# A change to a kernel

A Trainium2 kernel in raw Bass. Each change is traced through the code before it is run; then its result is given, and at the end why.

## The inputs

From the reference program:

~~~python
kernel_name = 'mk_sandwich_d2_jaxref_r8_b5b8ac'
~~~

The reference program's inputs, by name, type and shape:

~~~text
L0_attn_hidden_states: float32 [8, 512, 128]
L0_attn_Wq: float32 [128, 128]
L0_attn_bq: float32 [128]
L0_attn_Wk: float32 [128, 128]
L0_attn_bk: float32 [128]
L0_attn_Wv: float32 [128, 128]
L0_attn_bv: float32 [128]
L0_attn_Wo: float32 [128, 128]
L0_attn_bo: float32 [128]
L0_ffn_wqkv: float32 [2, 128, 1536]
L0_ffn_q_scale: float32 [2, 64]
L0_ffn_k_scale: float32 [2, 64]
L0_ffn_wo: float32 [2, 512, 128]
L0_ffn_ln_g: float32 [2, 128]
L0_ffn_ln_b: float32 [2, 128]
L0_ffn_w1: float32 [2, 128, 682]
L0_ffn_b1: float32 [2, 682]
L0_ffn_w2: float32 [2, 341, 128]
L0_ffn_b2: float32 [2, 128]
L1_attn_Wq: float32 [128, 128]
L1_attn_Wk: float32 [128, 128]
L1_attn_Wv: float32 [128, 128]
L1_attn_Wb: float32 [128, 4]
L1_attn_Wgamma: float32 [128, 4]
L1_attn_rot_logit: float32 [4]
L1_attn_conv_q: float32 [128, 4]
L1_attn_conv_k: float32 [128, 4]
L1_attn_conv_v: float32 [128, 4]
L1_attn_o_norm_w: float32 [32]
L1_attn_Wo: float32 [128, 128]
L1_attn_frac_conv_w: float32 [4, 128, 2]
L1_attn_frac_gate_w: float32 [128, 1]
L1_attn_frac_gate_b: float32 [1]
L1_attn_mixer_norm_w: float32 [128]
L1_ffn_w_gate: int32 [384, 128]
L1_ffn_w_up: int32 [384, 128]
L1_ffn_w_down: int32 [128, 384]
~~~

## The kernel

This version passes the check below. Parts that the changes do not touch are left out, as marked.

~~~python
from contextlib import ExitStack
import numpy as np
import concourse.bass as bass
from concourse import mybir
ALU = mybir.AluOpType
ACT = mybir.ActivationFunctionType
AX = mybir.AxisListType
F32 = mybir.dt.float32
BF16 = mybir.dt.bfloat16
I32 = mybir.dt.int32
P = 128
B, S = 8, 512
NT = S // P
LN_EPS = 1e-5
H0, HD0 = 16, 8
NPAIR = H0 // 2
NGROUP = H0 // 4
Q_PARTS = (0, 0, 1, 1, 0, 2)
K_PARTS = (0, 1, 0, 1, 2, 0)
MAX_ROW = len(Q_PARTS) * HD0
L1, H1, HD1, WIN = 2, 8, 64, 64
INNER = H1 * HD1
HID1 = int(P * 4 * 2 / 3)
HCH = [(c, min(P, HID1 - c)) for c in range(0, HID1, P)]
MASKED = -1e30
H2, HD2, TAPS, CHUNK, DILATIONS = 4, 32, 4, 32, 4
LEVELS = 4
HID3 = 384
HCH3 = HID3 // P
DEQUANT = float(np.float32(1.0 / 127.0))
MAGIC = 0x5F3759DF
class Count:
    def __init__(self, sem):
        self.sem, self.n = sem, 0
def up(count, ins):
    ins.then_inc(count.sem, 1)
    count.n += 1
    return count.n
def link(eng, count, ins):
    up(count, ins)
    eng.wait_ge(count.sem, count.n)
class Signals:
    def __init__(self, nc, ctx, batch=0):
        self.nc, self.ctx, self.batch, self.every = nc, ctx, batch, []
        (self.ln_centred, self.ln_copied, self.ln_squared, self.ln_var, self.ln_diag, self.ln_spread, self.ln_done,
         self.dve) = self.new("ln_centred ln_copied ln_squared ln_var ln_diag ln_spread ln_done dve")
    def new(self, names):
        counts = [Count(self.ctx.enter_context(self.nc.semaphore(f"{n}_{self.batch}"))) for n in names.split()]
        self.every += counts
        return counts
def clear(nc, signals):
    with nc.Block() as block:
        @block.gpsimd
        def _(pool):
            for s in signals:
                for count in s.every:
                    pool.sem_clear(count.sem)
    for s in signals:
        for count in s.every:
            count.n = 0
def in_turn(*programs):
    programs = list(programs)
    while programs:
        programs = [p for p in programs if next(p, "done") != "done"]
class Store:
    pass
def rsqrt_steps(dve, c, v, y, t):
    link(dve, c, dve.tensor_scalar(t.bitcast(I32), v.bitcast(I32), 1, None, ALU.arith_shift_right))
    link(dve, c, dve.tensor_scalar(y.bitcast(I32), t.bitcast(I32), -1.0, float(MAGIC), ALU.mult, ALU.add))
    for _ in range(3):
        link(dve, c, dve.tensor_tensor(t, y, y, ALU.mult))
        link(dve, c, dve.scalar_tensor_tensor(out=t, in0=t, scalar=-0.5, in1=v, op0=ALU.mult, op1=ALU.mult))
        link(dve, c, dve.scalar_tensor_tensor(out=y, in0=t, scalar=1.5, in1=y, op0=ALU.add, op1=ALU.mult))
def rsqrt_of_both(dve, signals, u, v, y, t):
    if u == 1:
        for s in signals:
            dve.wait_ge(s.dve.sem, s.dve.n)
        rsqrt_steps(dve, signals[1].dve, v, y, t)
class Norm:
    def __init__(self, m, signals, u):
        self.m, self.signals, self.s, self.u, b = m, signals, signals[u], u, m.norm_buffers[u]
        self.lnc, self.lnsq, self.diag = b.lnc, b.lnsq, b.diag
        self.var, self.rstd = (a[:, u * NT:(u + 1) * NT] for a in (m.var, m.rstd))
    def inverse_root(self, eps, src):
        m, s, dve = self.m, self.s, self.m.nc.vector
        up(s.dve, dve.tensor_scalar(self.var, src, 1.0, eps, ALU.mult, ALU.add))
        rsqrt_of_both(dve, self.signals, self.u, m.var[:], m.rstd[:], m.tmp[:])
        yield
        for t in range(NT):
            last = dve.tensor_scalar(self.diag[:, t * P:(t + 1) * P], m.ident[:], self.rstd[:, t:t + 1], None,
                                     ALU.mult)
            if t < NT - 1:
                up(s.dve, last)
        return last
# ... lines 95 to 107 left out
    def act(self, n, bank):
        m, s, act, ps = self.m, self.s, self.m.nc.scalar, self.m.ps
        act.wait_ge(s.ln_centred.sem, n + 1)
        if n:
            act.wait_ge(s.ln_done.sem, n)
        act.activation(self.lnc[:], ps[:, bank, :], ACT.Copy).then_inc(s.ln_copied.sem, 1)
        act.activation(self.lnsq[:], ps[:, bank, :], ACT.Square).then_inc(s.ln_squared.sem, 1)
        yield
    def dve(self, n, other, out, eps=LN_EPS):
        m, s, dve, ps = self.m, self.s, self.m.nc.vector, self.m.ps
        dve.wait_ge(s.ln_var.sem, n + 1)
        up(s.ln_diag, (yield from self.inverse_root(eps, ps[:, other, 0:NT])))
        yield
        dve.wait_ge(s.dve.sem, s.dve.n)
        dve.wait_ge(s.ln_spread.sem, n + 1)
        dve.wait_ge(s.ln_copied.sem, n + 1)
        up(s.ln_done, dve.tensor_tensor(out, self.lnc[:], ps[:, other, :], ALU.mult))
        yield
def attention_block(m, ctx):
    nc = m.nc
    sb = lambda name, shape, dt=F32: ctx.enter_context(nc.sbuf_tensor(name, shape, dt))
    signals, buffers = [], []
    for u in range(2):
        s, own = Signals(nc, ctx, u), Store()
        (s.qk_proj, s.v_proj, s.qk_f32, s.v_done, s.parts, s.placed, s.q_stack, s.k_stack, s.s_ready, s.maxed,
         s.m_parts, s.m_turned, s.q_full, s.st_ready, s.exp_done, s.av_done, s.o_copied, s.o_turned, s.att_done,
         s.a_turned, s.a_copied, s.y_ready, s.y_copied) = s.new(
            "qk_proj v_proj qk_f32 v_done parts placed q_stack k_stack s_ready maxed m_parts m_turned q_full "
            "st_ready exp_done av_done o_copied o_turned att_done a_turned a_copied y_ready y_copied")
        own.xn, own.rest, own.y, own.aT = (sb(f"a_{n}{u}", [P, S]) for n in ("xn", "rest", "y", "aT"))
        own.qk = sb(f"a_qk{u}", [P, 2, S])
        own.parts = sb(f"a_parts{u}", [P, 2, 3, S], BF16)
        own.kst, own.qst = sb(f"a_kst{u}", [P, H0, S], BF16), sb(f"a_qst{u}", [P, NPAIR, S], BF16)
        own.va = sb(f"a_va{u}", [P, NT, H0, 32])
        own.negm, own.mrest = sb(f"a_negm{u}", [P, H0, NT]), sb(f"a_mrest{u}", [P, NT, 2])
        own.mx = sb(f"a_mx{u}", [P, 2, NT, P], BF16)
        own.mxv = own.mx[:].rearrange("p r t (a c) -> p r t a c", a=2)
        own.prob = sb(f"a_prob{u}", [P, 4, 2, S])
        own.osb, own.att = sb(f"a_osb{u}", [P, S]), sb(f"a_att{u}", [P, NT, P])
        own.rec = sb(f"a_rec{u}", [P, NT, 4])
        signals.append(s)
        buffers.append(own)
    FIRST = 4
    SCORES = 4 * NT
    def scored_first(n):
        return max(0, (n + 1 - FIRST) * SCORES // (2 * NPAIR - FIRST))
    def scored(k):
        return min(SCORES * (NGROUP - 1), 2 * k + 4 if k else 0)
    with nc.Block() as block:
        @block.vector
        def _(dve):
            for s, o in zip(signals, buffers):
                link(dve, s.dve, dve.memset(o.va[:], 0.0))
                up(s.dve, dve.memset(o.va[:, :, :, HD0:HD0 + 1], 1.0))
        @block.gpsimd
        def _(pool):
            for s, o in zip(signals, buffers):
                up(s.q_stack, pool.memset(o.kst[:], 0.0))
                up(s.k_stack, pool.memset(o.mx[:], 0.0))
    clear(nc, signals)
    with nc.Fori(0, B // 2, 1) as b:
        x_pair = m.x[:, bass.ts(b, 2 * S)]
        with nc.Block() as block:
            @block.tensor
            def _(pe):
                def program(u):
# ... lines 174 to 184 left out
                    def place(n):
                        p, which = n // 2, n % 2
                        pe.wait_ge(s.parts.sem, which + 1)
                        if p:
                            pe.wait_ge((s.k_stack if which else s.q_stack).sem, p * (1 + which))
                        for part in range(3):
                            last = pe.matmul(ps[:, k0 + 2 + which, :], m.sel[:, which, p, part, :],
                                             o.parts[:, which, part, :], start=part == 0, stop=part == 2)
                        up(s.placed, last)
                        yield
                    def scores(g, i):
                        h, qt = 4 * g + i // 4, i % 4
                        n = 16 * g + i
                        pe.wait_ge(s.q_stack.sem, h // 2 + 1)
                        pe.wait_ge(s.k_stack.sem, h + 1)
                        if n >= 2:
                            pe.wait_ge(s.maxed.sem, n - 1)
                        elif n == 0:
                            pe.wait_ge(s.v_done.sem, 1)
                        if i == 0 and g:
                            pe.wait_ge(s.q_full.sem, 2 * g)
                        if i == 0 and g >= 3:
                            pe.wait_ge(s.att_done.sem, g - 2)
                        up(s.s_ready, pe.matmul(ps[:, k0 + n % 2, :], o.qst[:, h // 2, qt * P:(qt + 1) * P], o.kst[:, h, :],
                                                start=True, stop=True))
                        yield
                    def turn_max(g):
                        pe.wait_ge(s.m_parts.sem, g + 1)
                        for r in range(2):
                            for t in range(NT):
                                last = pe.matmul(ps[:, k0 + r, t * P:(t + 1) * P], o.mx[:, r, t, :], m.ident_bf[:],
                                                 start=True, stop=True)
                            up(s.m_turned, last)
                            yield
                    def scores_t(g, i, k2):
# ... lines 220 to 222 left out
                        if n == 0:
                            pe.wait_ge(s.q_stack.sem, NPAIR)
                            pe.wait_ge(s.k_stack.sem, H0)
                        else:
                            pe.wait_ge(s.exp_done.sem, n)
# ... lines 228 to 231 left out
                    def weigh(c):
                        g, kp = c // 2, c % 2
                        pe.wait_ge(s.exp_done.sem, 8 * (c + 1))
                        if kp == 0 and g:
                            pe.wait_ge(s.o_copied.sem, g)
                        for k2 in range(2):
                            for j in range(4):
                                last = pe.matmul(ps[32 * j:32 * j + 32, k0 + 3, :], o.va[:, 2 * kp + k2, 4 * g + j, :],
                                                 o.prob[:, j, k2, :], start=kp == 0 and k2 == 0,
                                                 stop=kp == 1 and k2 == 1)
                            if k2 == 1:
                                up(s.av_done, last)
                            yield
                    def products(g, i):
                        yield from scores_t(g, i, 0)
                        if i % 4 == 0 and 2 * g + i // 4 > 0:
                            yield from weigh(2 * g + i // 4 - 1)
                        yield from scores_t(g, i, 1)
                    def turn_out(g):
                        pe.wait_ge(s.o_copied.sem, g + 1)
                        pe.wait_ge(s.maxed.sem, SCORES * min(g + 3, NGROUP))
                        pe.wait_ge(s.q_full.sem, 2 * min(g + 3, NGROUP))
                        if g:
                            pe.wait_ge(s.att_done.sem, g)
                        for t in range(NT):
                            last = pe.transpose(ps[:, k0, t * P:(t + 1) * P], o.osb[:, t * P:(t + 1) * P], m.ident[:])
                        up(s.o_turned, last)
                        yield
                    for n in range(2 * NPAIR):
                        yield from place(n)
                        for i in range(scored_first(n - 1), scored_first(n)):
                            yield from scores(0, i)
                    yield from turn_max(0)
                    for g in range(NGROUP):
                        for i in range(8):
                            others = products(g, i)
                            for n in range(scored(8 * g + i), scored(8 * g + i + 1)):
                                next(others, None)
                                yield
                                yield from scores(1 + n // SCORES, n % SCORES)
                                if n % SCORES == SCORES - 1:
                                    yield from turn_max(1 + n // SCORES)
                            yield from others
                            if i == 5 and g:
                                yield from turn_out(g - 1)
                    yield from weigh(2 * NGROUP - 1)
                    yield from turn_out(NGROUP - 1)
                    pe.wait_ge(s.att_done.sem, NGROUP)
                    for t in range(NT):
                        last = pe.transpose(ps[:, k0, t * P:(t + 1) * P], o.att[:, t, :], m.ident[:])
                    up(s.a_turned, last)
                    yield
                    pe.wait_ge(s.a_copied.sem, 1)
                    up(s.y_ready, pe.matmul(ps[:, k0 + 1, :], m.wo[:], o.aT[:], start=True, stop=True))
                    yield
                    pe.wait_ge(s.y_copied.sem, 1)
                    yield from norm.pe(1, o.y[:], k0 + 2, k0 + 3)
                in_turn(program(0), program(1))
            @block.scalar
            def _(act):
                def program(u):
                    s, o, ps, norm, k0 = signals[u], buffers[u], m.ps, Norm(m, signals, u), 4 * u
                    yield from norm.act(0, k0)
                    act.wait_ge(s.qk_proj.sem, 1)
                    act.activation(o.qk[:, 0, :], ps[:, k0 + 2, :], ACT.Identity, bias=m.bq_scaled[:, 0:1],
                                   scale=HD0 ** -0.5).then_inc(s.qk_f32.sem, 1)
# ... lines 298 to 311 left out
                    for c in range(2 * NGROUP):
                        for j in range(4):
                            if j == 0 and c:
                                act.wait_ge(s.av_done.sem, c)
                            for k2 in range(2):
# ... lines 317 to 319 left out
                                yield
                        if c % 2 == 0 and c:
                            if c > 2:
                                act.wait_ge(s.o_turned.sem, c // 2 - 1)
# ... lines 324 to 338 left out
            def _(dve):
                def program(u):
# ... lines 341 to 343 left out
                    for t in range(NT):
                        last = dve.tensor_tensor(o.va[:, t, :, 0:HD0],
                                                 ps[:, k0, t * P:(t + 1) * P].rearrange("p (h d) -> p h d", h=H0),
                                                 m.bv[:].rearrange("p (h d) -> p h d", h=H0), ALU.add)
                        if t < NT - 1:
                            up(s.dve, last)
                    up(s.v_done, last)
                    yield
                    for w in range(2):
                        dve.wait_ge(s.qk_f32.sem, w + 1)
                        if w:
                            dve.wait_ge(s.parts.sem, 1)
                        link(dve, s.dve, dve.tensor_copy(o.parts[:, w, 0, :], o.qk[:, w, :]))
                        link(dve, s.dve, dve.tensor_tensor(o.rest[:], o.qk[:, w, :], o.parts[:, w, 0, :], ALU.subtract))
                        link(dve, s.dve, dve.tensor_copy(o.parts[:, w, 1, :], o.rest[:]))
                        up(s.parts, dve.tensor_tensor(o.parts[:, w, 2, :], o.rest[:], o.parts[:, w, 1, :], ALU.subtract))
                        yield
                    def maxima(g, i):
                        n = 16 * g + i
                        dve.wait_ge(s.s_ready.sem, n + 1)
                        up(s.maxed, dve.tensor_reduce(o.negm[:, 4 * g + i // 4, i % 4:i % 4 + 1], ps[:, k0 + n % 2, :], AX.X,
                                                      ALU.max, negate=True))
                        yield
                    def full_q(g):
                        dve.wait_ge(s.maxed.sem, 16 * (g + 1))
                        if g:
                            dve.wait_ge(s.m_turned.sem, 2 * g)
                        for r in range(2):
                            neg = o.negm[:, 4 * g + 2 * r:4 * g + 2 * r + 2, :].rearrange("p a t -> p t a")
                            link(dve, s.dve, dve.tensor_copy(o.mxv[:, r, :, :, MAX_ROW], neg))
                            link(dve, s.dve, dve.tensor_tensor(o.mrest[:], neg, o.mxv[:, r, :, :, MAX_ROW],
                                                               ALU.subtract))
                            link(dve, s.dve, dve.tensor_copy(o.mxv[:, r, :, :, MAX_ROW + 1], o.mrest[:]))
                            last = dve.tensor_tensor(o.mxv[:, r, :, :, MAX_ROW + 2], o.mrest[:],
                                                     o.mxv[:, r, :, :, MAX_ROW + 1], ALU.subtract)
                            if r == 0:
                                link(dve, s.dve, last)
                        up(s.m_parts, last)
                        yield
                        for r in range(2):
                            p = 2 * g + r
                            dve.wait_ge(s.m_turned.sem, p + 1)
                            up(s.q_full, dve.tensor_tensor(o.qst[:, p, :], o.qst[:, p, :], ps[:, k0 + r, :], ALU.add))
                            yield
                    def finish(g):
                        dve.wait_ge(s.o_turned.sem, g + 1)
                        out = ps[:, k0, :].rearrange("p (t j c) -> p t j c", t=NT, j=4)
                        link(dve, s.dve, dve.reciprocal(o.rec[:], out[:, :, :, HD0]))
                        up(s.att_done, dve.tensor_tensor(
                            o.att[:, :, 32 * g:32 * g + 32].rearrange("p t (j d) -> p t j d", j=4),
                            out[:, :, :, 0:HD0], o.rec[:].unsqueeze(3).to_broadcast([P, NT, 4, HD0]), ALU.mult))
                        yield
                    for n in range(2 * NPAIR):
                        for i in range(scored_first(n - 1), scored_first(n)):
                            yield from maxima(0, i)
                    yield from full_q(0)
                    for g in range(NGROUP):
                        for i in range(8):
                            for n in range(scored(8 * g + i), scored(8 * g + i + 1)):
                                yield from maxima(1 + n // SCORES, n % SCORES)
                                if n % SCORES == SCORES - 1:
                                    yield from full_q(1 + n // SCORES)
                            if i == 5 and g:
                                yield from finish(g - 1)
                    yield from finish(NGROUP - 1)
                    yield from norm.dve(1, k0 + 3, o.y[:])
                    dve.wait_ge(s.ln_done.sem, 2)
                    x_b = x_pair[:, u * S:(u + 1) * S]
                    up(s.dve, dve.tensor_tensor(x_b, x_b, o.y[:], ALU.add))
                in_turn(program(0), program(1))
        clear(nc, signals)
def local_block(m, ctx):
    nc = m.nc
    sb = lambda name, shape, dt=F32: ctx.enter_context(nc.sbuf_tensor(name, shape, dt))
    ssq, rn, rn_t = (sb(f"b_{n}", [P, 2, NT, 2, H1]) for n in ("ssq", "rn", "rn_t"))
    signals, buffers = [], []
    for u in range(2):
        s, own = Signals(nc, ctx, u), Store()
        (s.act, s.shifted, s.qkv_ready, s.q_raw, s.k_raw, s.v_raw, s.squared, s.summed, s.factors, s.k_scaled,
         s.swapped, s.rotated, s.q_turned, s.k_turned, s.q_t, s.k_t, s.scores_ready, s.neg_max, s.exp_done,
         s.own_turned, s.past_turned, s.own_kept, s.past_kept, s.p_scaled, s.o_ready, s.o_t, s.res_ready,
         s.stream, s.ga_ready, s.gelu_done, s.h_done, s.down_ready) = s.new(
            "act shifted qkv_ready q_raw k_raw v_raw squared summed factors k_scaled swapped rotated q_turned k_turned "
            "q_t k_t scores_ready neg_max exp_done own_turned past_turned own_kept past_kept p_scaled "
            "o_ready o_t res_ready stream ga_ready gelu_done h_done down_ready")
        signals.append(s)
        own.y, own.hT, own.hn = (sb(f"b_{n}{u}", [P, S]) for n in ("y", "hT", "hn"))
        own.raw, own.v = sb(f"b_raw{u}", [P, NT, 2, INNER]), sb(f"b_v{u}", [P, NT, INNER])
        own.ssq, own.rn = (a[:, u, :, :, :] for a in (ssq, rn))
        own.rq = sb(f"b_rq{u}", [P, NT, H1])
        own.rot = sb(f"b_rot{u}", [P, 2, INNER])
        own.qT, own.kT = sb(f"b_qT{u}", [P, 4, P]), sb(f"b_kT{u}", [P, H1, S])
        own.prob, own.pT = sb(f"b_prob{u}", [P, H1, 2 * P]), sb(f"b_pT{u}", [P, 2, 8, P])
        own.nmax, own.rden = sb(f"b_nmax{u}", [P, H1]), sb(f"b_rden{u}", [P, H1])
        own.nbias, own.den = sb(f"b_nbias{u}", [P, 2, H1]), sb(f"b_den{u}", [P, 2, H1])
        n = m.norm_buffers[u]
        own.swap = n.both
        own.sq = own.pT[:].rearrange("p f c k -> p (f c k)")[:, 0:2 * INNER].rearrange("p (j c) -> p j c", j=2)
        own.gel = own.rot
        own.oT = own.raw[:].rearrange("p t j (c k) -> p t j c k", c=4)[:, :, 0, :, :]
        own.hm = own.v
# ... lines 445 to 447 left out
        def _(dve):
            for s, o in zip(signals, buffers):
                up(s.dve, dve.memset(o.kT[:], 0.0))
                up(s.dve, dve.memset(o.prob[:], 0.0))
                up(s.dve, dve.memset(o.hT[:], 0.0))
    clear(nc, signals)
    with nc.Fori(0, B // 2, 1) as b:
        x_pair = m.x[:, bass.ts(b, 2 * S)]
        with nc.Block() as block:
# ... lines 457 to 492 left out
                        def scores(t, f):
                            n = NT * l + t
                            lo = P if t == 0 else WIN
                            pe.wait_ge(s.q_t.sem, n + 1)
                            pe.wait_ge(s.k_t.sem, 2 * n + 2)
                            if 2 * n + f:
                                pe.wait_ge(s.exp_done.sem, 4 * (2 * n + f))
                            for hh in range(4):
                                h = 4 * f + hh
                                dst = sc[:, hh, lo:2 * P]
                                pe.matmul(dst, o.qT[:, h // 2, :], o.kT[:, h, t * P + lo - P:(t + 1) * P],
                                          start=True, stop=False)
                                last = pe.matmul(dst, m.ident_bf[:], m.mask[:, lo - WIN:3 * WIN], start=False, stop=True)
                            up(s.scores_ready, last)
# ... lines 507 to 525 left out
                        def weigh(t):
                            n = NT * l + t
                            if n:
                                pe.wait_ge(s.o_t.sem, n)
                            past = 2 * (NT - 1) * l + 2 * t
                            pe.wait_ge(s.own_kept.sem, 2 * n + 2)
                            if past:
                                pe.wait_ge(s.past_kept.sem, past)
                            for c in range(H1 // 2):
                                for past in range(2 if t else 1):
                                    for h in (2 * c, 2 * c + 1):
                                        rows = slice(HD1 * (h % 2), HD1 * (h % 2 + 1))
                                        last = pe.matmul(ps[rows, k0 + 3, c * P:(c + 1) * P],
                                                         o.v[:, t - past, h * HD1:(h + 1) * HD1],
                                                         o.pT[:, h // 4, 4 * (1 - past) + h % 4, :],
                                                         start=past == 0, stop=past == 1 or t == 0)
                            up(s.o_ready, last)
# ... lines 543 to 585 left out
            def _(act):
                def program(u):
# ... lines 588 to 591 left out
                    def shift(n):
                        act.wait_ge(s.stream.sem, n + 1)
                        act.activation(o.hT[0:64, :], o.y[0:64, :], ACT.Copy).then_inc(s.shifted.sem, 1)
                        act.activation(o.hT[64:P, 1:S], o.y[64:P, 0:S - 1], ACT.Copy).then_inc(s.shifted.sem, 1)
                    for l in range(L1):
# ... lines 597 to 599 left out
                        for t in range(NT):
# ... lines 601 to 607 left out
                            if n:
                                act.wait_ge(s.summed.sem, n)
                            if l and t == 0:
                                act.wait_ge(s.o_ready.sem, NT * l)
                            act.activation(o.sq, o.raw[:, t, :, :], ACT.Square).then_inc(s.squared.sem, 1)
# ... lines 613 to 617 left out
                        for t in range(NT + 1):
# ... lines 619 to 633 left out
                            for f in range(2):
# ... lines 635 to 643 left out
                                if t < NT:
                                    lo = P if t == 0 else WIN
                                    act.wait_ge(s.neg_max.sem, 2 * n + f + 1)
                                    if n:
                                        act.wait_ge(s.own_turned.sem, 2 * n + f - 1)
                                        past = 2 * (NT - 1) * l + 2 * (t - 1) + f - 1
                                        if t and past > 0:
                                            act.wait_ge(s.past_turned.sem, past)
                                    for hh in range(4):
# ... lines 653 to 706 left out
            def _(dve):
                def program(u):
                    s, o, ps, norm = signals[u], buffers[u], m.ps, Norm(m, signals, u)
                    k0 = 4 * u
                    sc = ps[:, k0:k0 + 2, :].rearrange("p b c -> p (b c)").rearrange("p (h c) -> p h c", h=4)
                    heads = lambda a: a.rearrange("p (h d) -> p h d", h=H1)
                    yield from norm.dve(0, k0 + 1, o.y[:])
                    dve.wait_ge(s.ln_done.sem, 1)
                    up(s.stream, dve.tensor_scalar(o.y[:], o.y[:], 1.0, None, ALU.mult))
                    yield
                    for l in range(L1):
# ... lines 718 to 737 left out
                        def norms(lo, hi):
                            dve.wait_ge(s.summed.sem, NT * l + hi)
                            own = o.ssq[:, lo:hi, :, :].rearrange("p t j h -> p (t j h)")
                            up(s.dve, dve.tensor_scalar(own, own, 1e-24, None, ALU.max))
                            tiles = lambda a: a[:, :, lo:hi, :, :].rearrange("p u t j h -> p u (t j h)")
                            rsqrt_of_both(dve, signals, u, tiles(ssq), tiles(rn), tiles(rn_t))
                            yield
                            link(dve, s.factors, dve.tensor_scalar(o.rq[:, lo:hi, :], o.rn[:, lo:hi, 0, :], 8.0, None,
                                                                   ALU.mult))
                        first = None
# ... lines 748 to 767 left out
                        def scale(t, f):
                            n, hs, lo = NT * l + t, slice(4 * f, 4 * f + 4), P if t == 0 else WIN
                            dve.wait_ge(s.exp_done.sem, 4 * (2 * n + f + 1))
                            link(dve, s.dve, dve.reciprocal(o.rden[:, hs], o.den[:, t % 2, hs]))
                            part = o.prob[:, hs, lo:2 * P]
                            up(s.p_scaled, dve.tensor_tensor(
                                part, part, o.rden[:, hs].unsqueeze(2).to_broadcast([P, 4, 2 * P - lo]), ALU.mult))
                        for t in range(NT + 1):
# ... lines 776 to 783 left out
                            for f in range(2):
# ... lines 785 to 791 left out
                                if t < NT:
                                    lo = P if t == 0 else WIN
                                    hs = slice(4 * f, 4 * f + 4)
                                    dve.wait_ge(s.scores_ready.sem, 2 * n + f + 1)
                                    link(dve, s.dve, dve.tensor_reduce(o.nmax[:, hs], sc[:, :, lo:2 * P], AX.X, ALU.max,
                                                                       negate=True))
                                    if n >= 2:
# ... lines 799 to 801 left out
                                    yield
                                if f == 0 and t + 1 < NT:
                                    next(following)
                                    yield
# ... lines 806 to 829 left out
def delta_prepare(m, ctx, st):
    nc, ps = m.nc, m.ps
    sb = lambda name, shape, dt=F32: ctx.enter_context(nc.sbuf_tensor(name, shape, dt))
# ... lines 833 to 840 left out
    UNITS = 10
    ssq, rn, rn_t = (sb(f"c_{n}", [P, 2, 2, NT * H2]) for n in ("ssq", "rn", "rn_t"))
    shared = sb("c_shared", [P, 2 * UNITS, S])
    for u in range(2):
        s, own = Signals(nc, ctx, u), Store()
# ... lines 846 to 852 left out
        own.sg, own.act3, own.half_a, own.half_b = mine[:, 0, :], mine[:, 1:4, :], mine[:, 4:6, :], mine[:, 6:8, :]
        own.ktok, own.wide = (mine[:, i, :].rearrange("p (t c) -> p t c", t=NT) for i in (8, 9))
        own.tok = m.norm_buffers[u].both
        own.xp = sb(f"c_xp{u}", [P, TAPS - 1 + S])
        own.xn = own.xp[:, TAPS - 1:TAPS - 1 + S]
        own.bg = sb(f"c_bg{u}", [P, NT, 2, H2])
        own.ssq, own.rn = (a[:, u, :, :] for a in (ssq, rn))
        own.vk = sb(f"c_vk{u}", [P, NT, H2, 2, HD2])
        own.qT, own.kbT, own.kT = sb(f"c_qT{u}", [P, S]), sb(f"c_kbT{u}", [P, S]), sb(f"c_kT{u}", [P, H2, S])
        buffers.append(own)
    unit = lambda i: shared[:, i, :].rearrange("p (h c) -> p h c", h=H2)
    T, TT, X, NT_raw, att = ([unit(2 * i), unit(2 * i + 1)] for i in range(5))
    NTs = [[unit(10), unit(11)], [unit(12), unit(13)]]
    uw = [shared[:, 14, u * 2 * P:(u + 1) * 2 * P].rearrange("p (h a c) -> p h a c", h=H2, a=2) for u in range(2)]
    heads = lambda a: a.unsqueeze(1).to_broadcast([P, H2, P])
    bank = lambda k: ps[:, k, :].rearrange("p (h c) -> p h c", h=H2)
    g16 = lambda a: a.rearrange("p (g c) -> p g c", c=HD2)
    even_odd = lambda a: a.rearrange("p (g i two) -> p g two i", two=2, i=HD2 // 2)
    halves = lambda a: a.rearrange("p (g two i) -> p g two i", two=2, i=HD2 // 2)
    def summed(versions, t0, i, u):
        return versions * t0 + 2 * i + u + 1
    with nc.Block() as block:
        @block.vector
        def _(dve):
            for s, o in zip(signals, buffers):
                up(s.dve, dve.memset(o.kT[:], 0.0))
                up(s.dve, dve.memset(o.xp[:], 0.0))
    clear(nc, signals)
    with nc.Fori(0, B // 2, 1) as b:
        x_pair = m.x[:, bass.ts(b, 2 * S)]
        with nc.Block() as block:
# ... lines 884 to 994 left out
            def _(dve):
                def program(u):
# ... lines 997 to 1002 left out
                    for j in range(2):
                        yield
                        dve.wait_ge(s.tok_copied.sem, j + 1)
                        link(dve, s.dve, dve.tensor_tensor(halves(o.half_a[:, j, :]), even_odd(o.tok[:, j, :]),
                                                           halves(m.c_cos[:]), ALU.mult))
                        yield
# ... lines 1009 to 1021 left out
                    for j in range(2):
                        dve.wait_ge(s.rot_squared.sem, j + 1)
                        link(dve, s.dve, dve.tensor_reduce(o.ssq[:, j, :], g16(o.half_b[:, j, :]), AX.X, ALU.add))
                    up(s.dve, dve.tensor_scalar(o.ssq, o.ssq, 1e-6, None, ALU.add))
                    flat = lambda a: a[:].rearrange("p u j g -> p (u j g)")
                    rsqrt_of_both(dve, signals, u, flat(ssq), flat(rn), flat(rn_t))
                    yield
                    wide_rn = lambda j: o.rn[:, j, :].unsqueeze(2).to_broadcast([P, NT * H2, HD2])
                    up(s.q_norm, dve.tensor_tensor(g16(o.half_a[:, 0, :]), g16(o.half_a[:, 0, :]), wide_rn(0), ALU.mult))
                    up(s.k_norm, dve.tensor_tensor(g16(o.ktok[:].rearrange("p t c -> p (t c)")), g16(o.half_a[:, 1, :]),
# ... lines 1032 to 1034 left out
                    for t in range(NT):
                        link(dve, s.dve, dve.tensor_tensor(
                            o.half_b[:, 0, t * P:(t + 1) * P].rearrange("p (h c) -> p h c", h=H2),
                            o.ktok[:, t, :].rearrange("p (h c) -> p h c", h=H2),
# ... lines 1039 to 1041 left out
                in_turn(program(0), program(1))
        mine = lambda a, t: a[:, t % NT, bass.ts(b, 2), :][:, t // NT, :]
        with nc.Block() as block:
            @block.tensor
# ... lines 1046 to 1162 left out
            def _(dve):
                s = tile_signals
                for t0 in range(0, 2 * NT, 2):
                    for u in range(2):
                        t = t0 + u
                        dve.wait_ge(s.n_ready.sem, t + 1)
                        if t0:
                            dve.wait_ge(s.out_ready.sem, t - 1)
                        link(dve, s.dve, dve.tensor_tensor(T[u][:], bank(4 * u), heads(m.c_first[:, 0, :]), ALU.mult))
                        up(s.t_ready, dve.tensor_tensor(T[u][:], T[u][:], heads(m.ident[:]), ALU.add))
                        dve.wait_ge(s.nt_ready.sem, t + 1)
                        dve.wait_ge(s.nt_raw.sem, t + 1)
                        link(dve, s.dve, dve.tensor_tensor(TT[u][:], bank(4 * u + 1), heads(m.c_first[:, 1, :]),
                                                           ALU.mult))
                        up(s.tt_ready, dve.tensor_tensor(TT[u][:], TT[u][:], heads(m.ident[:]), ALU.add))
# ... lines 1178 to 1189 left out
                    for u in range(2):
# ... lines 1191 to 1193 left out
                        up(s.qp_done, dve.tensor_tensor(mine(st.qT, t), buffers[t // NT].qT[:, t % NT * P:(t % NT + 1) * P],
                                                        ps[:, 4 * u + 3, P:2 * P], ALU.subtract))
        clear(nc, signals + [tile_signals])
def delta_scan(m, ctx, st):
    nc = m.nc
    sb = lambda name, shape, dt=F32: ctx.enter_context(nc.sbuf_tensor(name, shape, dt))
    HB = B // 2
    signals, buffers = [], []
    for u in range(2):
        s, own = Signals(nc, ctx, u), Store()
# ... lines 1204 to 1206 left out
        own.w, own.q, own.k, own.u = (sb(f"s_{n}{u}", [P, HB, P]) for n in ("w", "q", "k", "u"))
        own.stack, own.decayed = sb(f"s_stack{u}", [P, HB, HD2]), sb(f"s_decayed{u}", [P, HB, HD2])
        own.diag = sb(f"s_diag{u}", [P, HB, P])
# ... lines 1210 to 1213 left out
        def _(dve):
            for s, o in zip(signals, buffers):
                up(s.dve, dve.memset(o.stack[:], 0.0))
                up(s.dve, dve.memset(o.diag[:], 0.0))
    clear(nc, signals)
    with nc.Fori(0, NT, 1) as t:
        now = lambda a, u: a[:, bass.ds(t, 1), :, :].rearrange("p a b c -> p (a b) c")[:, u * HB:(u + 1) * HB, :]
        with nc.Block() as block:
            @block.tensor
# ... lines 1223 to 1273 left out
            def _(dve):
                def program(u):
                    s, o, ps, k0 = signals[u], buffers[u], m.ps, 4 * u
                    half = slice(u * HB, (u + 1) * HB)
                    bank = lambda i, rows: ps[rows, k0 + i, 0:HB * P].rearrange("p (b c) -> p b c", c=P)
                    up(s.staged_k, dve.tensor_copy(o.k[:], now(st.k, u)))
                    yield
                    for r in range(4):
                        rows = slice(32 * r, 32 * r + 32)
                        g = st.g[:, bass.ds(t, 1), half, r:r + 1].rearrange("p a b c -> p (a b c)")
                        if r:
                            dve.wait_ge(s.stacked.sem, r)
                            dve.wait_ge(s.spread_act.sem, 2 * r)
                        link(dve, s.dve, dve.tensor_tensor(o.decayed[:], o.stack[:],
                                                           g.unsqueeze(2).to_broadcast([P, HB, HD2]), ALU.mult))
                        dve.wait_ge(s.ws_ready.sem, r + 1)
                        up(s.u_done, dve.tensor_tensor(o.u[rows, :, :], now(st.u, u)[rows, :, :], bank(0, rows),
                                                       ALU.subtract))
                        yield
                        dve.wait_ge(s.ku_ready.sem, r + 1)
# ... lines 1294 to 1306 left out
def delta_finish(m, ctx, st):
    nc = m.nc
    sb = lambda name, shape, dt=F32: ctx.enter_context(nc.sbuf_tensor(name, shape, dt))
    PAD = 2 ** (DILATIONS - 1)
# ... lines 1311 to 1313 left out
        s, own = Signals(nc, ctx, u), Store()
# ... lines 1315 to 1318 left out
        own.xp = sb(f"f_xp{u}", [P, PAD + S])
        own.xn = own.xp[:, PAD:PAD + S]
        own.osq, own.on, own.oT = sb(f"f_osq{u}", [P, NT, P]), sb(f"f_on{u}", [P, NT, P]), sb(f"f_oT{u}", [P, S])
        own.ssq, own.rn = (a[:, u * NT * H2:(u + 1) * NT * H2] for a in (ssq, rn))
        own.frac, own.fsq, own.gate, own.y = (sb(f"f_{n}{u}", [P, S]) for n in ("frac", "fsq", "gate", "y"))
# ... lines 1324 to 1327 left out
        def _(dve):
            for s, o in zip(signals, buffers):
                up(s.dve, dve.memset(o.xp[:], 0.0))
    clear(nc, signals)
    with nc.Fori(0, B // 2, 1) as b:
        x_pair = m.x[:, bass.ts(b, 2 * S)]
        o_pair = st.o[:, :, bass.ts(b, 2), :]
        g16 = lambda a: a.rearrange("p t (h c) -> p (t h) c", h=H2)
        with nc.Block() as block:
            @block.tensor
# ... lines 1338 to 1384 left out
            def _(dve):
                def program(u):
                    s, o, ps, norm, k0 = signals[u], buffers[u], m.ps, Norm(m, signals, u), 4 * u
                    o_b = o_pair[:, :, u, :]
                    dve.wait_ge(s.squared.sem, 1)
                    link(dve, s.dve, dve.tensor_reduce(o.ssq, g16(o.osq[:]), AX.X, ALU.add))
                    up(s.dve, dve.tensor_scalar(o.ssq, o.ssq, 1.0 / HD2, 1e-5, ALU.mult, ALU.add))
                    rsqrt_of_both(dve, signals, u, ssq[:], rn[:], rn_t[:])
# ... lines 1393 to 1429 left out
def gated_block(m, ctx):
    nc = m.nc
    sb = lambda name, shape, dt=F32: ctx.enter_context(nc.sbuf_tensor(name, shape, dt))
    signals, buffers = [], []
    for u in range(2):
        s, own = Signals(nc, ctx, u), Store()
        (s.gu_ready, s.gate_done, s.silu_done, s.h_done, s.y_ready, s.y_copied) = s.new(
            "gu_ready gate_done silu_done h_done y_ready y_copied")
        own.xn, own.y = sb(f"d_xn{u}", [P, S]), sb(f"d_y{u}", [P, S])
        own.sg, own.gated = sb(f"d_sg{u}", [P, 2, S]), sb(f"d_gated{u}", [P, 2, S])
        own.h = sb(f"d_h{u}", [P, HCH3, S])
# ... lines 1441 to 1506 left out
def build(nc, ins, out, blocks=range(4)):
    with ExitStack() as ctx:
        m = Store()
        m.nc = nc
        sb = lambda name, shape, dt=F32: ctx.enter_context(nc.sbuf_tensor(name, shape, dt))
        m.ps = ctx.enter_context(nc.psum_tensor("ps", [P, 8, S], F32))
# ... lines 1513 to 1520 left out
        loaded = ctx.enter_context(nc.semaphore("loaded"))
        ready = ctx.enter_context(nc.semaphore("ready"))
        loaded_b = ctx.enter_context(nc.semaphore("loaded_b"))
        ready_b = ctx.enter_context(nc.semaphore("ready_b"))
        loaded_d = ctx.enter_context(nc.semaphore("loaded_d"))
        ready_d = ctx.enter_context(nc.semaphore("ready_d"))
        loaded_c = ctx.enter_context(nc.semaphore("loaded_c"))
        ready_c = ctx.enter_context(nc.semaphore("ready_c"))
        chain_c = ctx.enter_context(nc.semaphore("chain_c"))
        stored = ctx.enter_context(nc.semaphore("stored"))
# ... lines 1531 to 1535 left out
        with ExitStack() as own:
            sa = lambda name, shape, dt=F32: own.enter_context(nc.sbuf_tensor(name, shape, dt))
            def taken(n, shape):
                dst = sa("a_" + n, shape)
                loads.append((dst[:], ins["a_" + n]))
                return dst
# ... lines 1542 to 1550 left out
                def _(sp):
                    for dst, src in loads:
                        sp.dma_start(dst, src).then_inc(loaded, 16)
                    sp.wait_ge(loaded, 16 * len(loads))
                @block.vector
                def _(dve):
                    dve.wait_ge(loaded, 16 * len(loads))
                    dve.tensor_scalar(m.bq_scaled[:], m.bq[:], HD0 ** -0.5, None, ALU.mult).then_inc(ready, 1)
            if 0 in blocks:
                attention_block(m, own)
        if 1 in blocks:
            with ExitStack() as own:
                sa = lambda name, shape, dt=F32: own.enter_context(nc.sbuf_tensor(name, shape, dt))
                todo = []
                def load(dst, src):
                    todo.append((dst[:], src))
                    return dst
# ... lines 1568 to 1586 left out
                    def _(sp):
                        for dst, src in todo:
                            sp.dma_start(dst, src).then_inc(loaded_b, 16)
                        sp.wait_ge(loaded_b, 16 * len(todo))
                    @block.vector
                    def _(dve):
                        dve.wait_ge(loaded_b, 16 * len(todo))
                        for w in m.layer:
                            for j in range(2):
                                for t in range(NT):
                                    dve.tensor_tensor(w.tab_direct[:, t, j, :], w.tab_direct[:, t, j, :],
                                                      w.qk_scale[:, j, :], ALU.mult).then_inc(ready_b, 1)
                                    for half in range(2):
                                        o, i = slice(32 * half, 32 * half + 32), slice(32 - 32 * half, 64 - 32 * half)
                                        dve.tensor_tensor(w.tab_swap[:, t, j, o], w.tab_swap[:, t, j, o],
                                                          w.qk_scale[:, j, i], ALU.mult).then_inc(ready_b, 1)
                local_block(m, own)
        if 2 in blocks:
            with ExitStack() as own:
                sa = lambda name, shape, dt=F32: own.enter_context(nc.sbuf_tensor(name, shape, dt))
                todo = []
                def load(name, shape, src=None):
                    dst = sa(name, shape)
                    todo.append((dst[:], ins[name] if src is None else src))
                    return dst
# ... lines 1612 to 1624 left out
                with ExitStack() as once:
                    so = lambda name, shape: once.enter_context(nc.sbuf_tensor(name, shape, F32))
# ... lines 1627 to 1631 left out
                        def _(sp):
                            for dst, src in todo:
                                sp.dma_start(dst, src).then_inc(loaded_c, 16)
                        @block.scalar
                        def _(act):
                            act.wait_ge(loaded_c, 16 * len(todo))
                            act.activation(mix[:], m.c_rot[:], ACT.Sigmoid).then_inc(ready_c, 1)
# ... lines 1639 to 1664 left out
        if 3 in blocks:
            with ExitStack() as own:
                sa = lambda name, shape, dt=F32: own.enter_context(nc.sbuf_tensor(name, shape, dt))
# ... lines 1668 to 1673 left out
                    def _(sp):
                        for dst, src in ints:
                            sp.dma_start(dst[:], src).then_inc(loaded_d, 16)
                    @block.vector
                    def _(dve):
                        dve.wait_ge(loaded_d, 16 * len(ints))
                        for dst, (src, _) in zip((m.d_gate, m.d_up, m.d_down), ints):
                            dve.tensor_scalar(dst[:], src[:], DEQUANT, None, ALU.mult).then_inc(ready_d, 1)
# ... lines 1682 to 1684 left out
            def _(sp):
                sp.dma_start(out, m.x[:]).then_inc(stored, 16)
                sp.wait_ge(stored, 16)
# ... lines 1688 to 1700 left out
def layout(inputs):
# ... lines 1702 to 1755 left out
    d["c_wo"], d["c_o_norm"] = f["L1_attn_Wo"], col(np.tile(f["L1_attn_o_norm_w"], H2))
# ... lines 1757 to 1767 left out
def kernel(**inputs):
    import concourse.bacc as bacc
    from concourse.bass_utils import run_bass_kernel_spmd
    arrays = layout(inputs)
    nc = bacc.Bacc("TRN2", target_bir_lowering=False, num_devices=1)
    ins = {n: nc.dram_tensor("in_" + n, a.shape, mybir.dt.from_np(a.dtype), kind="ExternalInput").ap()
           for n, a in arrays.items()}
    out = nc.dram_tensor("out_xT", (P, B * S), F32, kind="ExternalOutput").ap()
    build(nc, ins, out)
    r = run_bass_kernel_spmd(nc, [{"in_" + n: a for n, a in arrays.items()}], core_ids=[0])
    xT = np.asarray(r.results[0]["out_xT"])
    return np.ascontiguousarray(xT.T).reshape(B, S, P)
~~~

## The check

Each version is built for the chip and then run in the instruction-level simulator with its race detector on. The run must end, and the outputs must be finite and agree with the reference within bounds. A version can fail by a data race, a semaphore race, a deadlock, NaN or inf, wrong values, a read of memory that it has not written, or a refusal by the build. The simulator fills memory that was never written with NaN and refuses most reads of bytes that still belong to an earlier tile.

## Change 1, to the kernel above

~~~diff
--- before.py
+++ after.py
@@ -139,7 +139,7 @@
         own.parts = sb(f"a_parts{u}", [P, 2, 3, S], BF16)
         own.kst, own.qst = sb(f"a_kst{u}", [P, H0, S], BF16), sb(f"a_qst{u}", [P, NPAIR, S], BF16)
         own.va = sb(f"a_va{u}", [P, NT, H0, 32])
-        own.negm, own.mrest = sb(f"a_negm{u}", [P, H0, NT]), sb(f"a_mrest{u}", [P, NT, 2])
+        own.negm, own.mrest = sb(f"a_negm{u}", [P, H0, NT]), sb(f"a_mrest{u}", [P, 2, NT, 2])
         own.mx = sb(f"a_mx{u}", [P, 2, NT, P], BF16)
         own.mxv = own.mx[:].rearrange("p r t (a c) -> p r t a c", a=2)
         own.prob = sb(f"a_prob{u}", [P, 4, 2, S])
@@ -265,15 +265,18 @@
                     for g in range(NGROUP):
                         for i in range(8):
                             others = products(g, i)
-                            for n in range(scored(8 * g + i), scored(8 * g + i + 1)):
+                            before = scored(8 * g + i)
+                            if before and before % SCORES == 0 and before > scored(8 * g + i - 1):
+                                yield from others
+                                yield from turn_max(before // SCORES)
+                            if i == 6 and g:
+                                yield from others
+                                yield from turn_out(g - 1)
+                            for n in range(before, scored(8 * g + i + 1)):
                                 next(others, None)
                                 yield
                                 yield from scores(1 + n // SCORES, n % SCORES)
-                                if n % SCORES == SCORES - 1:
-                                    yield from turn_max(1 + n // SCORES)
                             yield from others
-                            if i == 5 and g:
-                                yield from turn_out(g - 1)
                     yield from weigh(2 * NGROUP - 1)
                     yield from turn_out(NGROUP - 1)
                     pe.wait_ge(s.att_done.sem, NGROUP)
@@ -364,22 +367,18 @@
                         up(s.maxed, dve.tensor_reduce(o.negm[:, 4 * g + i // 4, i % 4:i % 4 + 1], ps[:, k0 + n % 2, :], AX.X,
                                                       ALU.max, negate=True))
                         yield
-                    def full_q(g):
+                    def max_parts(g):
                         dve.wait_ge(s.maxed.sem, 16 * (g + 1))
                         if g:
                             dve.wait_ge(s.m_turned.sem, 2 * g)
-                        for r in range(2):
-                            neg = o.negm[:, 4 * g + 2 * r:4 * g + 2 * r + 2, :].rearrange("p a t -> p t a")
-                            link(dve, s.dve, dve.tensor_copy(o.mxv[:, r, :, :, MAX_ROW], neg))
-                            link(dve, s.dve, dve.tensor_tensor(o.mrest[:], neg, o.mxv[:, r, :, :, MAX_ROW],
-                                                               ALU.subtract))
-                            link(dve, s.dve, dve.tensor_copy(o.mxv[:, r, :, :, MAX_ROW + 1], o.mrest[:]))
-                            last = dve.tensor_tensor(o.mxv[:, r, :, :, MAX_ROW + 2], o.mrest[:],
-                                                     o.mxv[:, r, :, :, MAX_ROW + 1], ALU.subtract)
-                            if r == 0:
-                                link(dve, s.dve, last)
-                        up(s.m_parts, last)
-                        yield
+                        neg = o.negm[:, 4 * g:4 * g + 4, :].rearrange("p (r a) t -> p r t a", r=2)
+                        row = lambda i: o.mxv[:, :, :, :, MAX_ROW + i]
+                        link(dve, s.dve, dve.tensor_copy(row(0), neg))
+                        link(dve, s.dve, dve.tensor_tensor(o.mrest[:], neg, row(0), ALU.subtract))
+                        link(dve, s.dve, dve.tensor_copy(row(1), o.mrest[:]))
+                        up(s.m_parts, dve.tensor_tensor(row(2), o.mrest[:], row(1), ALU.subtract))
+                        yield
+                    def full_q(g):
                         for r in range(2):
                             p = 2 * g + r
                             dve.wait_ge(s.m_turned.sem, p + 1)
@@ -396,15 +395,19 @@
                     for n in range(2 * NPAIR):
                         for i in range(scored_first(n - 1), scored_first(n)):
                             yield from maxima(0, i)
+                    yield from max_parts(0)
                     yield from full_q(0)
                     for g in range(NGROUP):
                         for i in range(8):
-                            for n in range(scored(8 * g + i), scored(8 * g + i + 1)):
+                            before, after = scored(8 * g + i), scored(8 * g + i + 1)
+                            if before and before % SCORES == 0 and before > scored(8 * g + i - 1):
+                                yield from full_q(before // SCORES)
+                            if i == 6 and g:
+                                yield from finish(g - 1)
+                            for n in range(before, after):
                                 yield from maxima(1 + n // SCORES, n % SCORES)
-                                if n % SCORES == SCORES - 1:
-                                    yield from full_q(1 + n // SCORES)
-                            if i == 5 and g:
-                                yield from finish(g - 1)
+                            if after % SCORES == 0 and after > before:
+                                yield from max_parts(after // SCORES)
                     yield from finish(NGROUP - 1)
                     yield from norm.dve(1, k0 + 3, o.y[:])
                     dve.wait_ge(s.ln_done.sem, 2)
~~~

### Trace

1. The hunks in order.
 - `own.mrest` grows from `[P, NT, 2]` to `[P, 2, NT, 2]`.
 - The PE loop moves `turn_max` from after the last score of a group to the head of the next trip, behind `yield from others`. It moves `turn_out(g - 1)` from the end of i=5 to the head of i=6. Banks k0 and k0+1; semaphores m_parts, m_turned, o_turned.
 - `full_q` is split. `max_parts(g)` now holds the bf16 splitting, as four instructions over both r. `full_q(g)` keeps the additions into `qst`.
 - The DVE loop calls `max_parts` at the end of a trip, and `full_q` and `finish` at the head of the next.

2. Trip numbers, with k = 8g+i, SCORES = 16 and limit 48. scored(0)=0, (1)=6, (5)=14, (6)=16, (7)=18, (13)=30, (14)=32, (21)=46, (22)=48, (23)=48.
 - PE condition `before and before % SCORES == 0 and before > scored(8 * g + i - 1)`: true at k=6 (16>14), k=14 (32>30) and k=22 (48>46). At k=23, 48>48 is false. At k=0 `before` is 0, so scored(-1) is never evaluated. The calls are turn_max(1), (2), (3).
 - DVE condition `after % SCORES == 0 and after > before`: true at k=5, 13 and 21, giving max_parts(1), (2), (3). At k=22 and later, after equals before. `full_q` uses the PE's condition and gets 1, 2, 3.
 - Group 0 is handled before the loop by `max_parts(0)` and `full_q(0)`, opposite `turn_max(0)`. Every group gets each call exactly once.

3. Are the merged operands legal and equal in value? `neg` takes heads 4g..4g+3 as `(r a) t -> r t a`, with steps 8, 1, 4 and counts 2, 4, 2: three free dimensions that do not merge. The existing `tensor_tensor` with `even_odd(o.tok[:, j, :])` also has three free dimensions (steps 32, 1, 2) that do not merge. The Trainium skill's Vector scalar-operand page gives this layout three 3-D patterns. `row(i)` has steps 512, 128, 64, which merge into one. Each shape is [P, 2, 4, 2]. Head 4g+2r+a lands at `mx[:, r, t, 64a+48+i]`, as the two old passes placed it. All starts are partition 0, so no quadrants differ. `mrest` adds 32 bytes per program, too little for a space question.

4. Order inside `max_parts`. Op 1 writes row 0 and is linked; op 2 reads neg and row 0, writes mrest and is linked; op 3 writes row 1 and is linked; op 4 reads mrest and row 1, writes row 2 and increments m_parts. Each read-after-write pair has a wait, which the Vector page requires even on one engine. `neg` is covered by `dve.wait_ge(s.maxed.sem, 16 * (g + 1))`.
 Can the next call overwrite mrest while op 4 still reads it? `max_parts(g)` for g≥1 waits m_turned 2g. The PE issues that increment only after `pe.wait_ge(s.m_parts.sem, g)` has passed in turn_max(g-1), so op 4 has completed. The same wait protects `mx` from being rewritten during turn_max's reads.

5. Does `full_q` lose its protection by losing the maxed wait? It still waits m_turned p+1. Turn_max(g) waited m_parts g+1, and max_parts had waited maxed 16(g+1). So every score matmul that read the old `qst` pairs has finished, because maxima waited s_ready for each. `qst[:, p]` is then written with bank k0+r complete.

6. Banks k0 and k0+1 at k=5 and 6. The last score (n=31 globally) goes to bank k0+1. The PE then runs products(0,6) whole, then turn_max(1) behind m_parts 2, which implies maxed 32, so both banks have been read. DVE full_q(1) reads bank k0 after m_turned 3 and bank k0+1 after m_turned 4. The next writer is scores(2,0) in the same trip, with `pe.wait_ge(s.q_full.sem, 2 * g)` = 4, so both reads are over. scores(2,1) follows that wait on the same queue.
 Part of `scores_t` is left out, but moving it ahead of turn_max only requires that it not need group 1's result. products(0,6) belongs to group 0, whose q_full 2 was produced before the loop; group 1's products start at k=8.

7. k=14, where both moved calls meet. PE order: products(1,6), turn_max(2), turn_out(0), scores(3,0). turn_max(2) needs m_parts 3, issued by the DVE at k=13 after its maxima, with m_turned 4 from k=6. turn_out(0) waits o_copied 1, maxed 48 and q_full 6.
 - maxed 48 is groups 0 to 2, all scored by k=13.
 - q_full 6 comes from DVE full_q(2), which stands before `finish(0)` in trip 14.
 - o_copied 1 comes from ACT after c=2. PE weigh(2) at k=12 already required it.
 Then finish(0) gets o_turned 1 and gives att_done 1. scores(3,0) waits q_full 6 and att_done 1 before reusing bank k0. DVE maxima(3,0) is placed after finish(0), so no cycle forms.

8. The later trips. At k=22, turn_max(3) needs m_parts 4 from k=21 with m_turned 6. turn_out(1) needs maxed 64, q_full 8, o_copied 2 and att_done 1. ACT's copy at c=4 waits o_turned 1, issued at k=14, before c=4 (k=16 to 19). At k=30, turn_out(2) needs o_copied 3 from ACT c=6 (k=24 to 27), which waits o_turned 2, issued at k=22. weigh(4) at k=20 and weigh(6) at k=28 need o_copied 2 and 3, still reachable. After the loop, turn_out(3) and finish(3) keep their places.

9. Could interleaving the two programs on each queue close a cycle? Both programs yield at the same positions, since the conditions depend only on g and i. A DVE step of u=0 can sit behind the previous step of u=1, which depends on an earlier PE step of u=1, already issued ahead of the blocked PE step. Each changed step waits first and increments last, so the order of steps 6 to 8 carries over. An exhausted `others` makes `next(others, None)` return None, leaving an empty step at k=6, 14, 22 without error.

10. Semaphore counts. m_parts reaches 4, m_turned 8, q_full 8, att_done 4, each still raised by one engine. `clear(nc, signals)` is untouched, and `s.dve` links wait their own current count.

11. Weighing: no fault was found. The riskiest new access is scores(3,0) writing bank k0 right after turn_max(2), full_q(2), turn_out(0) and finish(0) in one trip. It is closed by `pe.wait_ge(s.att_done.sem, g - 2)` together with the q_full wait. The forecast is a pass; what remains open is the left-out part of scores_t.

Verdict before the run: it passes the check (chance of passing: 93 in 100).

### Result

The version passed the check.

## Why change 1 passed

A near version deadlocked:

~~~text
DeadlockException: Deadlock detected!
simulate(): machine quiescent with 33 timeline(s) still parked — deadlock:
  core 0 I-1060: parked on SemWait { wait: SyncWait { sync_type: semaphore, id: 130, ant_name: Some("q_full_0"), wait_mode: sem_ge_imm, wait_value: Some(6), wait_reg: None }, receive_overhead_ns: 29 }
  core 0 I-1846: parked on SemWait { wait: SyncWait { sync_type: semaphore, id: 131, ant_name: Some("st_ready_0"), wait_mode: sem_ge_imm, wait_value: Some(29), wait_reg: None }, receive_overhead_ns: 8 }
[cut]
~~~

From that version to this one:

~~~diff
--- before.py
+++ after.py
@@ -270,4 +270,7 @@
                                 yield from others
                                 yield from turn_max(before // SCORES)
+                            if i == 6 and g:
+                                yield from others
+                                yield from turn_out(g - 1)
                             for n in range(before, scored(8 * g + i + 1)):
                                 next(others, None)
@@ -275,6 +278,4 @@
                                 yield from scores(1 + n // SCORES, n % SCORES)
                             yield from others
-                            if i == 5 and g:
-                                yield from turn_out(g - 1)
                     yield from weigh(2 * NGROUP - 1)
                     yield from turn_out(NGROUP - 1)
@@ -402,10 +403,10 @@
                             if before and before % SCORES == 0 and before > scored(8 * g + i - 1):
                                 yield from full_q(before // SCORES)
+                            if i == 6 and g:
+                                yield from finish(g - 1)
                             for n in range(before, after):
                                 yield from maxima(1 + n // SCORES, n % SCORES)
                             if after % SCORES == 0 and after > before:
                                 yield from max_parts(after // SCORES)
-                            if i == 5 and g:
-                                yield from finish(g - 1)
                     yield from finish(NGROUP - 1)
                     yield from norm.dve(1, k0 + 3, o.y[:])
~~~

The tight place is trip k = 14 (g = 1, i = 6). There `turn_out(0)` runs `pe.wait_ge(s.q_full.sem, 2 * min(g + 3, NGROUP))`, which is 6. The sixth increment comes from `full_q(2)`, which needs m_turned 6, and that comes from `turn_max(2)` on the PE's own queue.

`full_q` and `turn_max` for group 2 now stand at the head of k = 14. What keeps the order right is `if i == 6 and g:`, placed after that block on both engines: the PE issues `turn_max(2)` and then `turn_out(0)`, and DVE runs `full_q(2)` and then `finish(0)`.

The near version kept `if i == 5 and g:`, the end of k = 13. Its `turn_out(0)` waits for q_full 6 while `turn_max(2)` is still behind it on the PE. Its `finish(0)` likewise precedes `full_q(2)` on DVE and waits for o_turned. The message shows this: `q_full_0` parked at 6. `st_ready_0` parked at 29 fits as well: 14 trips with two `scores_t` calls each give 28, and the 29th belongs to k = 14.

The rule comes from the code: an in-order queue must not wait for a count whose producer depends on a later instruction of that queue.

On a chip. No chip run of this version is shown, and a pass in the simulator leaves that open.

The trace in hindsight. Step 7 decided it: it orders turn_max(2), full_q(2), turn_out(0) and finish(0) in k = 14 and finds the source of q_full 6. Step 8 lists the waits of k = 22 but does not name the source of q_full 8, which is `full_q(3)` at the head of that trip.

Step 9 is false in "leaving an empty step at k=6, 14, 22". At k = 6 and 14 the score loop makes two trips, so two empty steps each. At k = 22 scored(22) and scored(23) are both 48, so `next(others, None)` does not run there. The verdict is unaffected.

Steps 7 and 8 infer ACT's o_copied increments, whose lines are left out. Step 6 assumes `scores_t` needs nothing from group 1. The pass settles those doubts and the interleaving in step 9 for the simulator only.

To carry over. When a transpose or reduction step is delayed to a later loop trip on an in-order engine queue, list every wait on counts that descend from it and check that none stands earlier on that queue, or on the partner engine's queue.
